# A change to a kernel

A Trainium2 kernel in raw Bass for eight cores. Each change is traced through the code before it is run; then its result is given, and at the end why.

## The inputs

The reference program's inputs, by name, type and shape, before any split over the cores:

~~~text
L0_attn_x: float32 [8, 2048, 1024]
L0_attn_wq: float32 [1024, 128]
L0_attn_wk: float32 [1024, 128]
L0_attn_wv: float32 [1024, 128]
L0_attn_wo: float32 [128, 1024]
L0_ffn_router_weight: float32 [32, 1024]
L0_ffn_router_bias: float32 [32]
L0_ffn_gate_w: float32 [32, 512, 1024]
L0_ffn_up_w: float32 [32, 512, 1024]
L0_ffn_down_w: float32 [32, 1024, 512]
L0_ffn_shared_gate_w: float32 [1024, 1024]
L0_ffn_shared_up_w: float32 [1024, 1024]
L0_ffn_shared_down_w: float32 [1024, 1024]
~~~

## The kernel

This version passes the check below. Parts that the changes do not touch are left out, as marked.

~~~python
import numpy as np
import concourse.bass as bass
import concourse.mybir as mybir
from concourse.bass_utils import run_bass_kernel_spmd
from concourse.bass import IndirectOffsetOnAxis
from contextlib import ExitStack
F32 = mybir.dt.float32
BF16 = mybir.dt.bfloat16
I32 = mybir.dt.int32
U32 = mybir.dt.uint32
AF = mybir.ActivationFunctionType
ALU = mybir.AluOpType
AX = mybir.AxisListType
SCALE_ATT = 1.0 / (128.0 ** 0.5)
NEG_BIG = -1.0e30
T = 2048
NR = 32
H, I, DH, SH_I = 1024, 512, 128, 1024
NE = NR + 2
TT = T // 128
NTW = 512
NNT = T // NTW
KC = H // 128
IC = I // 128
NSUB = NTW // 128
NSCHED = (4 * T) // 128 + 32
NL = 4
PL = NSCHED // NL
XB = 3
SEM_NAMES = (
    "s_x0", "s_x1", "s_x2", "s_x3", "s_bias", "s_w", "s_rw", "s_pool", "s_pe", "s_dve", "dv",
    "ln_mv", "ln_rs", "ln_sc", "ln_x", "ln_tr", "ln_cp", "ln_st0", "ln_st1",
    "rt_mm", "rt_sg", "rt_sel", "rt_rk", "rt_ab", "rt_r", "rt_row",
    "w_sh0", "w_sh1",
    "sh_g", "sh_u", "sh_act", "sh_mul", "sh_d", "sh_acc",
    "sp_x0", "sp_x1", "sp_x2", "sp_tr", "sp_xt",
    "sp_wg0", "sp_wg1", "sp_wg2", "sp_wg3",
    "sp_g", "sp_u", "sp_act", "sp_mul", "sp_th", "sp_ht", "sp_d", "sp_ev",
    "sp_st0", "sp_st1", "sp_st2", "sp_st3",
    "mg_ld0", "mg_ld1", "mg_acc",
    "at_pj", "at_pc", "at_sc", "at_nms", "at_ex", "at_rs", "at_tr", "at_tc",
    "at_cx", "at_cs", "at_ct", "at_cc", "at_o", "at_oc",
    "y_st",
)
class Tick:
    def __init__(self, sem):
        self.sem = sem
        self.n = 0
    def __call__(self, ins):
        ins.then_inc(self.sem, 1)
        self.n += 1
        return self.n
def build_program():
    nc = bass.Bass("TRN2", target_bir_lowering=False)
    x_in = nc.dram_tensor("x", [T, H], F32, kind="ExternalInput").ap()
    wq_in = nc.dram_tensor("wq", [H, DH], F32, kind="ExternalInput").ap()
    wk_in = nc.dram_tensor("wk", [H, DH], F32, kind="ExternalInput").ap()
    wv_in = nc.dram_tensor("wv", [H, DH], F32, kind="ExternalInput").ap()
    wo_in = nc.dram_tensor("wo", [DH, H], F32, kind="ExternalInput").ap()
    rw_in = nc.dram_tensor("rw", [128, KC * 32], F32, kind="ExternalInput").ap()
    rb_in = nc.dram_tensor("rb", [32], F32, kind="ExternalInput").ap()
    wall_in = nc.dram_tensor("wall", [NR * 128, 12288], F32, kind="ExternalInput").ap()
    wsh_in = nc.dram_tensor("wsh", [2, 128, 12288], F32, kind="ExternalInput").ap()
    y_out = nc.dram_tensor("y", [T, H], F32, kind="ExternalOutput").ap()
    xln_d = nc.dram_tensor("xln_d", [T, 1024], BF16, kind="Internal").ap()
    pout_d = nc.dram_tensor("pout_d", [4 * T, 1024], F32, kind="Internal").ap()
    ctx = ExitStack()
    S = {n: ctx.enter_context(nc.semaphore(n)) for n in SEM_NAMES}
    def sb(name, shape, dt):
        return ctx.enter_context(nc.sbuf_tensor(name, shape, dt))
    def psum(name, shape, dt):
        return ctx.enter_context(nc.psum_tensor(name, shape, dt))
    x_sb = sb("x_sb", [128, TT * 1024], F32)
    xfm = sb("xfm", [128, KC * T], BF16)
    xln = sb("xln", [128, 2 * 1024], BF16)
    wT_sb = [sb(f"wT{b}", [128, 12288], BF16) for b in range(3)]
    wL = [w[:, 0:12288] for w in wT_sb] + [xfm[:, 0:12288]]
    mgb = [wT_sb[b][:, 0:8192].bitcast(F32) for b in (0, 2)]
    xg2 = sb("xg2", [128, 1024], BF16)
    xgT = sb("xgT", [128, 2 * 1024], BF16)
    sG = sb("sG", [128, IC * NTW], BF16)
    hfm = sb("hfm", [128, IC * NTW], BF16)
    xg = [xln[:, 0:1024], xln[:, 1024:2048], xg2[:, :]]
    hb = [sG[:, 1024:1536], sG[:, 1536:2048]]
    hT = [hfm[:, 0:512], hfm[:, 512:1024]]
    qfm = wT_sb[1][:, 0 * T:1 * T]
    kfm = wT_sb[1][:, 1 * T:2 * T]
    vtm = wT_sb[1][:, 2 * T:3 * T]
    ctxfm = wT_sb[1][:, 3 * T:4 * T]
    wqb, wkb, wvb, wob = (wT_sb[1][:, 4 * T + 1024 * a:4 * T + 1024 * (a + 1)]
                          for a in range(4))
    arow2 = [xln[:, 0:T], sG[:, 0:T]]
    aT = hfm[:, 0:T]
    ctxscr = sb("ctxscr", [128, 128], BF16)
    rwT = sb("rwT", [128, KC * 32], BF16)
    bias_row = sb("bias_row", [1, 32], F32)
    bias_bc = sb("bias_bc", [128, 32], F32)
    ones1 = sb("ones1", [1, 128], F32)
    ident = sb("ident", [128, 128], BF16)
    maskc = sb("maskc", [128, 128], F32)
    bnscr = sb("bnscr", [128, 24], F32)
    mv = sb("mv", [128, 2 * TT], F32)
    rstd = sb("rstd", [128, TT], F32)
    nmrs = sb("nmrs", [128, TT], F32)
    lnt1 = sb("lnt1", [128, TT], F32)
    iota_m = sb("iota_m", [128, 128], BF16)
    iota_j = sb("iota_j", [128, NSCHED], BF16)
    tril4 = sb("tril4", [128, 16], F32)
    ones128 = sb("ones128", [128, 128], BF16)
    mx8 = sb("mx8", [128, 8 * TT], F32)
    ix8 = sb("ix8", [128, 8 * TT], U32)
    gsm = [sb(f"gsm{i}", [128, 64], F32) for i in range(4)]
    wsum = sb("wsum", [128, TT], F32)
    nti = sb("nti", [128, 32], I32)
    ntf = sb("ntf", [128, 32], F32)
    scan = [sb(f"scan{i}", [128, 48], F32) for i in range(2)]
    dhi = sb("dhi", [128, 4 * TT], BF16)
    dlo = sb("dlo", [128, 4 * TT], BF16)
    didx = sb("didx", [128, 4 * TT], I32)
    rsum = sb("rsum", [128, NSCHED], F32)
    rzero = sb("rzero", [128, NSCHED], F32)
    ATS = []
    for ci in range(2):
        ATS.append({nm: sb(f"at_{nm}{ci}", [128, wdt], F32) for nm, wdt in (
            ("part", 4), ("nm", 1), ("nms", 1), ("sum", 1), ("rinv", 1))})
    spool = sb("spool", [128, 2048], F32)
    xtail = xfm[:, 12288:16384].bitcast(F32)
    mixsc = [spool[:, 0:1024], spool[:, 1024:2048], xtail[:, 0:1024], xtail[:, 1024:2048]]
    triu128 = sb("triu128", [128, 128], BF16)
    selbf = sb("selbf", [128, 512], BF16)
    jcol = sb("jcol", [128, 1], F32)
    dst4i = sb("dst4i", [128, 4 * TT], I32)
    e4f = sb("e4f", [128, 4 * TT], F32)
    w4a = sb("w4a", [128, 4 * TT], F32)
    iota_e = sb("iota_e", [128, 32], F32)
    rowi = sb("rowi", [128, NSCHED], I32)
    srow = sb("srow", [128, NSCHED], I32)
    rq = sb("rq", [128, NSCHED], I32)
    rqf = sb("rqf", [128, NSCHED], F32)
    kval = sb("kval", [128, 4 * TT], BF16)
    idxwi = sb("idxwi", [128, NSCHED], I32)
    pGU = [psum(f"pgu{i}", [128, 512], F32) for i in range(4)]
    pD0 = psum("pd0", [128, 512], F32)
    pD1 = psum("pd1", [128, 512], F32)
    pT = psum("pt", [128, 1024], BF16)
    pXb = psum("px", [128, 1024], BF16)
    pX = pXb[:, :].bitcast(F32)
    pD = (pD0, pD1)
    pL = (pT, pXb)
    xfm3 = xfm[:, :].rearrange("p (c t) -> p c t", c=KC)
    mv2 = mv[:, :].rearrange("p (t two) -> p t two", two=2)
    wr = wT_sb[1][:, :].bitcast(F32)
    scores = wr[:, 0:512]
    sfc = wr[:, 512:1024]
    rt0 = wr[:, 1024:1536]
    rt1 = wr[:, 1536:2048]
    oh = wr[:, 2048:4096]
    prod = wr[:, 4096:6144]
    dstf = gsm[0]
    cmp_j = wr[:, 512:512 + 32 * NSCHED]
    schedf = wr[:, 3584:3584 + NSCHED]
    schede = wr[:, 3712:3712 + NSCHED]
    oha = [wT_sb[1][:, 8192 + 512 * i:8192 + 512 * (i + 1)] for i in range(2)]
    ohb = [wT_sb[1][:, 9216 + 768 * i:9216 + 768 * (i + 1)] for i in range(2)]
    pTf = pT[:, :].bitcast(F32)
    pCnt = pTf[:, 0:32]
    pR = pTf[:, 64:64 + 2 * NSCHED]
    def pe_setup(te):
        te.wait_ge(S["s_pool"], POOL_CONSTS)
        te.wait_ge(S["s_bias"], 16)
        te.matmul(pX[:, 0:32], ones1[0:1, :], bias_row[0:1, :],
                  start=True, stop=True).then_inc(S["s_pe"], 1)
        te.wait_ge(S["s_dve"], 1)
        te.wait_ge(S["s_rw"], 16)
    def pe_ln_tile(te, n, t):
        m = TT * n + t
        xl = xln[:, 1024 * (t % 2):1024 * (t % 2 + 1)]
        te.wait_ge(S["ln_x"], m + 1)
        if m >= 2:
            te.wait_ge(S["ln_cp"], m - 1)
        for kk in range(KC):
            i_ = te.transpose(pL[t % 2][:, 128 * kk:128 * (kk + 1)],
                              xl[:, 128 * kk:128 * (kk + 1)], ident[:, :])
        i_.then_inc(S["ln_tr"], 1)
    def pe_routing(te, inv):
        te.wait_ge(S["ln_cp"], TT * (2 * inv + 1))
        for t in range(TT):
            for kk in range(KC):
                i_ = te.matmul(pX[:, 32 * t:32 * (t + 1)],
                               xfm[:, T * kk + 128 * t:T * kk + 128 * (t + 1)],
                               rwT[:, 32 * kk:32 * (kk + 1)],
                               start=(kk == 0), stop=(kk == KC - 1))
        i_.then_inc(S["rt_mm"], 1)
    def pe_rank(te, inv):
        te.wait_ge(S["rt_sel"], inv + 1)
        te.wait_ge(S["rt_sg"], inv + 1)
        te.wait_ge(S["ln_cp"], TT * (2 * inv + 1))
        te.matmul(pX[:, 0:512], triu128[:, :], selbf[:, 0:512], start=True, stop=False)
        for t in range(TT - 1):
            n = TT - 1 - t
            te.matmul(pX[:, 32 * (t + 1):512].rearrange("p (n e) -> p n e", e=32), ones128[:, :],
                      selbf[:, 32 * t:32 * (t + 1)].unsqueeze(1).broadcast_to([128, n, 32]),
                      start=False, stop=(t == TT - 2))
        for t in range(TT):
            i_ = te.matmul(pCnt, ones128[:, :], selbf[:, 32 * t:32 * (t + 1)],
                           start=(t == 0), stop=(t == TT - 1))
        i_.then_inc(S["rt_rk"], 1)
    def pe_rows(te, inv, t):
        te.wait_ge(S["rt_ab"], TT * inv + t + 1)
        for k in range(4):
            i_ = te.matmul(pR, oha[t % 2][:, 128 * k:128 * (k + 1)],
                           ohb[t % 2][:, 192 * k:192 * (k + 1)],
                           start=(t == 0 and k == 0), stop=(t == TT - 1 and k == 3))
        i_.then_inc(S["rt_r"], 1)
# ... lines 215 to 249 left out
                        te.wait_ge(S["sh_acc"], 8 * blk_ + gi - 1)
                    for c in range(IC):
                        o = 8192 + 1024 * c + 512 * h2
                        i_ = te.matmul(
                            pb[:, 0:512],
                            hfm[:, NTW * c + 128 * s_:NTW * c + 128 * (s_ + 1)],
                            wT[:, o:o + 512], start=(c == 0), stop=(c == IC - 1))
                    i_.then_inc(S["sh_d"], 1)
                if a == 0 and nt == 0:
                    pe_rank(te, inv)
        te.wait_ge(S["sh_acc"], 64 * (inv + 1))
        te.wait_ge(S["rt_row"], inv + 1)
    def pe_sp_xtr(te, inv, k):
        J = NSCHED * inv + k
        te.wait_ge(S[f"sp_x{k % XB}"], 16 * ((NSCHED // XB) * inv + k // XB + 1))
        te.wait_ge(S["sp_xt"], J)
        for kk in range(KC):
            i_ = te.transpose(pT[:, 128 * kk:128 * (kk + 1)],
                              xg[k % XB][:, 128 * kk:128 * (kk + 1)], ident[:, :])
        i_.then_inc(S["sp_tr"], 1)
    def pe_sp_htr(te, inv, k):
        J = NSCHED * inv + k
        te.wait_ge(S["sp_mul"], J + 1)
        te.wait_ge(S["sp_ht"], J)
        for c in range(IC):
            i_ = te.transpose(pXb[:, 128 * c:128 * (c + 1)],
                              hb[k % 2][:, 128 * c:128 * (c + 1)], ident[:, :])
        i_.then_inc(S["sp_th"], 1)
    def pe_sp_down(te, inv, k):
        J = NSCHED * inv + k
        b = k % NL
        te.wait_ge(S["sp_ht"], J + 1)
        for h2 in range(2):
            if 2 * J + h2 >= 2:
                te.wait_ge(S["sp_ev"], 2 * J + h2 - 1)
            for c in range(IC):
                o = 8192 + 1024 * c + 512 * h2
                i_ = te.matmul(pD[h2][:, 0:512], hT[k % 2][:, 128 * c:128 * (c + 1)],
                               wL[b][:, o:o + 512], start=(c == 0), stop=(c == IC - 1))
            i_.then_inc(S["sp_d"], 1)
    def pe_sparse(te, inv):
        pe_sp_xtr(te, inv, 0)
        for k in range(NSCHED):
            J = NSCHED * inv + k
            b = k % NL
            n_ = 16 * (PL * inv + k // NL + 1)
            xT = xgT[:, 1024 * (k % 2):1024 * (k % 2 + 1)]
            te.wait_ge(S["sp_xt"], J + 1)
            te.wait_ge(S[f"sp_wg{b}"], n_)
            if k >= 2:
                te.wait_ge(S["sp_act"], J - 1)
            for kk in range(KC):
                i_ = te.matmul(pGU[k % 2][:, 0:512], xT[:, 128 * kk:128 * (kk + 1)],
                               wL[b][:, 512 * kk:512 * (kk + 1)],
                               start=(kk == 0), stop=(kk == KC - 1))
            i_.then_inc(S["sp_g"], 1)
            if k >= 1:
                pe_sp_htr(te, inv, k - 1)
            if k >= 2:
                te.wait_ge(S["sp_mul"], J - 1)
            for kk in range(KC):
                i_ = te.matmul(pGU[2 + k % 2][:, 0:512], xT[:, 128 * kk:128 * (kk + 1)],
                               wL[b][:, 4096 + 512 * kk:4096 + 512 * (kk + 1)],
                               start=(kk == 0), stop=(kk == KC - 1))
            i_.then_inc(S["sp_u"], 1)
            if k + 1 < NSCHED:
                pe_sp_xtr(te, inv, k + 1)
            if k >= 1:
                pe_sp_down(te, inv, k - 1)
        pe_sp_htr(te, inv, NSCHED - 1)
        pe_sp_down(te, inv, NSCHED - 1)
    def pe_attention(te):
        te.wait_ge(S["ln_cp"], 2 * TT)
        te.wait_ge(S["s_w"], 64)
        for w, wb_ in enumerate((wqb, wkb)):
            for nt in range(NNT):
                te.wait_ge(S["at_pc"], NNT * w + nt)
                for kk in range(KC):
                    i_ = te.matmul(pGU[w][:, 0:NTW], wb_[:, 128 * kk:128 * (kk + 1)],
                                   xfm[:, T * kk + NTW * nt:T * kk + NTW * (nt + 1)],
                                   start=(kk == 0), stop=(kk == KC - 1))
                i_.then_inc(S["at_pj"], 1)
        for tg in range(4):
            te.wait_ge(S["at_pc"], 8 + tg)
            for ts_ in range(4):
                tt_ = 4 * tg + ts_
                for kk in range(KC):
                    i_ = te.matmul(pGU[2][:, 128 * ts_:128 * (ts_ + 1)],
                                   xfm[:, T * kk + 128 * tt_:T * kk + 128 * (tt_ + 1)],
                                   wvb[:, 128 * kk:128 * (kk + 1)],
                                   start=(kk == 0), stop=(kk == KC - 1))
# ... lines 341 to 347 left out
    def pe_at_out(te, t):
        for h2 in range(2):
            m = 2 * t + h2
            if m >= 2:
                te.wait_ge(S["at_oc"], m - 1)
            te.matmul(pD[h2][:, 0:512], ctxfm[:, 128 * t:128 * (t + 1)],
                      wob[:, 512 * h2:512 * (h2 + 1)],
                      start=True, stop=True).then_inc(S["at_o"], 1)
    def pe_at_scores(te, qi):
        for j in range(qi + 1):
            bk = j // 4
            if j % 4 == 0 and qi >= 1:
                te.wait_ge(S["at_ex"], EXPS[qi - 1] + min(bk, NBK[qi - 1] - 1) + 1)
            i_ = te.matmul(pGU[bk][:, 128 * (j % 4):128 * (j % 4 + 1)],
                           qfm[:, 128 * qi:128 * (qi + 1)], kfm[:, 128 * j:128 * (j + 1)],
                           start=True, stop=True)
        i_.then_inc(S["at_sc"], 1)
# ... lines 365 to 388 left out
        for inv in range(2):
# ... lines 390 to 406 left out
    def dve_setup(v, dv):
        dv(v.memset(scan[0][:, :], 0.0))
        dv(v.memset(scan[1][:, :], 0.0))
        v.wait_ge(S["s_pe"], 1)
        v.tensor_copy(out=bias_bc[:, :], in_=pX[:, 0:32]).then_inc(S["s_dve"], 1)
        v.wait_ge(S["s_dve"], 1)
    def dve_ln(v, dv, n):
        aggr = [dv.n, dv.n]
        for t in range(TT + 1):
            if t < TT:
# ... lines 417 to 432 left out
                v.tensor_scalar(out=lnt1[:, t:t + 1], in0=mv2[:, t, 1:2], scalar1=1e-5,
                                scalar2=None, op0=ALU.add).then_inc(S["ln_mv"], 1)
            if t >= 1:
                u = t - 1
# ... lines 437 to 439 left out
                v.scalar_tensor_tensor(out=nmrs[:, u:u + 1], in0=mv2[:, u, 0:1], scalar=-1.0,
                                       in1=rstd[:, u:u + 1], op0=ALU.mult,
                                       op1=ALU.mult).then_inc(S["ln_sc"], 1)
    def dve_select(v, dv, inv):
        sfc3 = sfc.rearrange("p (g j) -> p g j", j=8)
# ... lines 445 to 449 left out
        k = dv(v.tensor_tensor(
            out=sfc_te, in0=scores.rearrange("p (t e) -> p t e", e=32),
            in1=bias_bc[:, :].unsqueeze(1).broadcast_to([128, TT, 32]), op=ALU.add))
        v.wait_ge(dv.sem, k)
        k = dv(v.tensor_reduce(out=m1, in_=sfc3, axis=AX.X, op=ALU.max))
# ... lines 455 to 458 left out
        v.wait_ge(dv.sem, k)
        dv(v.tensor_reduce(out=cnt, in_=rt0_3, axis=AX.X, op=ALU.add))
        k = dv(v.scalar_tensor_tensor(out=rt1, in0=rt0, scalar=NEG_BIG, in1=sfc,
                                      op0=ALU.mult, op1=ALU.add))
        v.wait_ge(dv.sem, k)
        dv(v.tensor_reduce(out=m2, in_=rt1_3, axis=AX.X, op=ALU.max))
        k = dv(v.tensor_scalar(out=cnt, in0=cnt, scalar1=1.5, scalar2=NEG_BIG,
                               op0=ALU.is_lt, op1=ALU.mult))
        v.wait_ge(dv.sem, k)
        k = dv(v.tensor_tensor(out=cnt, in0=cnt, in1=m1, op=ALU.add))
        v.wait_ge(dv.sem, k)
        k = dv(v.tensor_tensor(out=m2, in0=m2, in1=cnt, op=ALU.max))
        v.wait_ge(dv.sem, k)
        k = dv(v.tensor_tensor(out=gs, in0=m1, in1=m2, op=ALU.add))
        v.wait_ge(dv.sem, k)
        gs3 = gs.rearrange("p (t g) -> p t g", g=4)
# ... lines 475 to 478 left out
        dv(v.tensor_tensor(out=gt4, in0=other, in1=own, op=ALU.is_gt))
        k = dv(v.tensor_tensor(out=eq4, in0=other, in1=own, op=ALU.is_equal))
        v.wait_ge(dv.sem, k)
        k = dv(v.tensor_tensor(
            out=rt1[:, 0:256].rearrange("p (t h) -> p t h", h=16),
            in0=rt1[:, 0:256].rearrange("p (t h) -> p t h", h=16),
            in1=tril4[:, :].unsqueeze(1).broadcast_to([128, TT, 16]), op=ALU.mult))
        v.wait_ge(dv.sem, k)
        k = dv(v.tensor_tensor(out=rt0[:, 0:256], in0=rt0[:, 0:256], in1=rt1[:, 0:256],
                               op=ALU.add))
        v.wait_ge(dv.sem, k)
        k = dv(v.tensor_reduce(out=cnt, in_=rt0[:, 0:256].rearrange("p (g h) -> p g h", h=4),
                               axis=AX.X, op=ALU.add))
        v.wait_ge(dv.sem, k)
        k = dv(v.tensor_scalar(out=cnt, in0=cnt, scalar1=1.5, scalar2=None, op0=ALU.is_lt))
        v.wait_ge(dv.sem, k)
        k = dv(v.tensor_tensor(out=rt1_3, in0=sfc3,
                               in1=cnt.unsqueeze(2).broadcast_to([128, 64, 8]),
                               op=ALU.mult))
        v.wait_ge(dv.sem, k)
        for t in range(TT):
# ... lines 500 to 514 left out
        with nc.allow_low_precision(reason="sums of 0 and 1 up to 4 are exact"):
            v.tensor_reduce(out=selbf[:, :].rearrange("p (t e) -> p t e", e=32),
                            in_=oh.rearrange("p (t k e) -> p t e k", k=4, e=32),
                            axis=AX.X, op=ALU.add).then_inc(S["rt_sel"], 1)
    def dve_weigh(v, dv, inv):
        oh4 = oh.rearrange("p (t k e) -> p t k e", k=4, e=32)
        prod4 = prod.rearrange("p (t k e) -> p t k e", k=4, e=32)
        sc4 = scores.rearrange("p (t e) -> p t e", e=32).unsqueeze(2)
        k = dv(v.tensor_tensor(out=prod4, in0=oh4, in1=sc4.broadcast_to([128, TT, 4, 32]),
                               op=ALU.mult))
        v.wait_ge(dv.sem, k)
        k = dv(v.tensor_reduce(out=w4a[:, :], in_=prod.rearrange("p (c e) -> p c e", e=32),
                               axis=AX.X, op=ALU.add))
        v.wait_ge(dv.sem, k)
        k = dv(v.tensor_reduce(out=wsum[:, :],
                               in_=w4a[:, :].rearrange("p (t k) -> p t k", k=4),
                               axis=AX.X, op=ALU.add))
        v.wait_ge(dv.sem, k)
        k = dv(v.tensor_scalar(out=wsum[:, :], in0=wsum[:, :], scalar1=1e-20, scalar2=None,
                               op0=ALU.add))
        v.wait_ge(dv.sem, k)
        k = dv(v.reciprocal(out=wsum[:, :], in_=wsum[:, :]))
        v.wait_ge(dv.sem, k)
        w4_3 = w4a[:, :].rearrange("p (t k) -> p t k", k=4)
        k = dv(v.scalar_tensor_tensor(
            out=w4_3, in0=w4_3, scalar=1.25,
            in1=wsum[:, :].unsqueeze(2).broadcast_to([128, TT, 4]),
            op0=ALU.mult, op1=ALU.mult))
    def dve_place(v, dv, inv):
        v.wait_ge(S["rt_rk"], inv + 1)
        k = dv(v.tensor_scalar(out=nti[:, :], in0=pCnt, scalar1=127.0, scalar2=None,
                               op0=ALU.add))
        v.wait_ge(dv.sem, k)
        k = dv(v.tensor_scalar(out=nti[:, :], in0=nti[:, :], scalar1=7, scalar2=None,
                               op0=ALU.arith_shift_right))
        v.wait_ge(dv.sem, k)
# ... lines 551 to 553 left out
        for n, sh in enumerate((1, 2, 4, 8, 16)):
            v.wait_ge(dv.sem, k)
            src, dst = scan[n % 2], scan[(n + 1) % 2]
            k = dv(v.tensor_tensor(out=dst[:, 16:48], in0=src[:, 16:48],
                                   in1=src[:, 16 - sh:48 - sh], op=ALU.add))
        v.wait_ge(dv.sem, k)
        k = dv(v.tensor_tensor(out=ntf[:, :], in0=scan[1][:, 16:48], in1=ntf[:, :],
                               op=ALU.subtract))
        v.wait_ge(dv.sem, k)
        k = dv(v.tensor_scalar(out=ntf[:, :], in0=ntf[:, :], scalar1=128.0, scalar2=None,
                               op0=ALU.mult))
        v.wait_ge(dv.sem, k)
        k = dv(v.tensor_tensor(
            out=rt0.rearrange("p (t e) -> p t e", e=32),
            in0=pX[:, 0:512].rearrange("p (t e) -> p t e", e=32),
            in1=ntf[:, :].unsqueeze(1).broadcast_to([128, TT, 32]), op=ALU.add))
        v.wait_ge(dv.sem, k)
        k = dv(v.tensor_tensor(
            out=prod.rearrange("p (t k e) -> p t k e", k=4, e=32),
            in0=oh.rearrange("p (t k e) -> p t k e", k=4, e=32),
            in1=rt0.rearrange("p (t e) -> p t e", e=32).unsqueeze(2).broadcast_to(
                [128, TT, 4, 32]), op=ALU.mult))
        v.wait_ge(dv.sem, k)
        k = dv(v.tensor_reduce(out=dstf[:, :], in_=prod.rearrange("p (c e) -> p c e", e=32),
                               axis=AX.X, op=ALU.add))
        v.wait_ge(dv.sem, k)
        k = dv(v.tensor_copy(out=dst4i[:, :], in_=dstf[:, :]))
        v.wait_ge(dv.sem, k)
        k = dv(v.tensor_scalar(out=didx[:, :], in0=dst4i[:, :], scalar1=7, scalar2=None,
                               op0=ALU.arith_shift_right))
        v.wait_ge(dv.sem, k)
        k = dv(v.tensor_copy(out=dhi[:, :], in_=didx[:, :]))
        v.wait_ge(dv.sem, k)
        k = dv(v.tensor_scalar(out=didx[:, :], in0=dst4i[:, :], scalar1=127, scalar2=None,
                               op0=ALU.bitwise_and))
        v.wait_ge(dv.sem, k)
        k = dv(v.tensor_copy(out=dlo[:, :], in_=didx[:, :]))
        v.wait_ge(dv.sem, k)
    def dve_onehot(v, dv, inv, t):
        p = t % 2
        b4 = ohb[p].rearrange("p (k h j) -> p k h j", k=4, h=2)
        if t >= 2:
            v.wait_ge(S["rt_r"], TT * inv + t - 1)
        k = dv(v.tensor_tensor(
            out=b4[:, :, 0, :], in0=iota_j[:, :].unsqueeze(1).broadcast_to([128, 4, NSCHED]),
            in1=dhi[:, 4 * t:4 * (t + 1)].unsqueeze(2).broadcast_to([128, 4, NSCHED]),
            op=ALU.is_equal))
        dv(v.tensor_tensor(
            out=oha[p].rearrange("p (k m) -> p k m", k=4),
            in0=iota_m[:, :].unsqueeze(1).broadcast_to([128, 4, 128]),
            in1=dlo[:, 4 * t:4 * (t + 1)].unsqueeze(2).broadcast_to([128, 4, 128]),
            op=ALU.is_equal))
        v.wait_ge(dv.sem, k)
        k = dv(v.tensor_tensor(
            out=b4[:, :, 1, :], in0=b4[:, :, 0, :],
            in1=kval[:, 4 * t:4 * (t + 1)].unsqueeze(2).broadcast_to([128, 4, NSCHED]),
            op=ALU.mult))
        v.wait_ge(dv.sem, k)
        v.tensor_scalar(out=b4[:, :, 0, :], in0=b4[:, :, 0, :], scalar1=jcol[:, 0:1],
                        scalar2=None, op0=ALU.mult).then_inc(S["rt_ab"], 1)
    def dve_slots(v, dv, inv):
        v.wait_ge(S["rt_ab"], TT * (inv + 1))
        k = dv(v.tensor_tensor(
            out=cmp_j.rearrange("p (j e) -> p j e", e=32),
            in0=scan[1][:, 16:48].unsqueeze(1).broadcast_to([128, NSCHED, 32]),
            in1=iota_j[:, :].unsqueeze(2).broadcast_to([128, NSCHED, 32]), op=ALU.is_le))
        v.wait_ge(dv.sem, k)
        k = dv(v.tensor_reduce(out=schedf, in_=cmp_j.rearrange("p (j e) -> p j e", e=32),
                               axis=AX.X, op=ALU.add))
        dv(v.memset(schede, 0.0))
        v.wait_ge(dv.sem, k)
        k = dv(v.tensor_scalar(out=schedf, in0=schedf, scalar1=128.0, scalar2=jcol[:, 0:1],
                               op0=ALU.mult, op1=ALU.add))
        v.wait_ge(dv.sem, k)
        for l in range(NL):
            k = dv(v.tensor_tensor(out=schede[:, PL * l + 1:PL * (l + 1)],
                                   in0=schedf[:, PL * l + 1:PL * (l + 1)],
                                   in1=schedf[:, PL * l:PL * (l + 1) - 1], op=ALU.is_equal))
        v.wait_ge(dv.sem, k)
        dv(v.scalar_tensor_tensor(out=idxwi[:, :], in0=schede, scalar=65536.0, in1=schedf,
                                  op0=ALU.mult, op1=ALU.add))
        v.wait_ge(S["rt_r"], TT * (inv + 1))
        k = dv(v.tensor_scalar(out=rzero[:, :], in0=pR[:, NSCHED:2 * NSCHED], scalar1=0.0,
                               scalar2=100000.0, op0=ALU.is_equal, op1=ALU.mult))
        v.wait_ge(dv.sem, k)
        k = dv(v.tensor_copy(out=rq[:, :], in_=pR[:, NSCHED:2 * NSCHED]))
        v.wait_ge(dv.sem, k)
        k = dv(v.tensor_scalar(out=rq[:, :], in0=rq[:, :], scalar1=2, scalar2=None,
                               op0=ALU.arith_shift_right))
        dv(v.tensor_scalar(out=rsum[:, :], in0=pR[:, NSCHED:2 * NSCHED], scalar1=128.0,
                           scalar2=-512.0, op0=ALU.mult, op1=ALU.add))
        v.wait_ge(dv.sem, k)
        k = dv(v.tensor_copy(out=rqf[:, :], in_=rq[:, :]))
        v.wait_ge(dv.sem, k)
        dv(v.tensor_scalar(out=rqf[:, :], in0=rqf[:, :], scalar1=128.0, scalar2=-128.0,
                           op0=ALU.mult, op1=ALU.add))
        k = dv(v.tensor_tensor(out=rzero[:, :], in0=rzero[:, :], in1=pR[:, 0:NSCHED],
                               op=ALU.add))
        v.wait_ge(dv.sem, k)
        k = dv(v.tensor_tensor(out=srow[:, :], in0=rsum[:, :], in1=rzero[:, :], op=ALU.add))
        v.wait_ge(dv.sem, k)
        v.tensor_tensor(out=rowi[:, :], in0=rqf[:, :], in1=rzero[:, :],
                        op=ALU.add).then_inc(S["rt_row"], 1)
    def dve_shared(v, dv, inv):
        for a in range(2):
            for nt in range(NNT):
                blk_ = (2 * inv + a) * NNT + nt
                for c in range(IC):
                    i = IC * blk_ + c
                    if a == 0 and nt in (1, 2):
                        for t in range(8 * nt - 8 + 2 * c, 8 * nt - 6 + 2 * c):
                            dve_onehot(v, dv, inv, t)
                    v.wait_ge(S["sh_u"], i + 1)
                    v.wait_ge(S["sh_act"], i + 1)
                    if c == 0 and blk_ >= 1:
                        v.wait_ge(S["sh_d"], 8 * blk_)
                    v.tensor_mul(out=hfm[:, NTW * c:NTW * (c + 1)],
                                 in0=pGU[2 * (c % 2) + 1][:, 0:NTW],
                                 in1=sG[:, NTW * c:NTW * (c + 1)]).then_inc(S["sh_mul"], 1)
                for gi in range(2 * NSUB):
                    D = 8 * blk_ + gi
                    t_tile = NSUB * nt + gi // 2
                    h2 = gi % 2
                    xsub = x_sb[:, 1024 * t_tile + 512 * h2:1024 * t_tile + 512 * (h2 + 1)]
                    v.wait_ge(S["sh_d"], D + 1)
                    if a == 1:
                        v.wait_ge(S["sh_acc"], D - 31)
                    v.scalar_tensor_tensor(out=xsub, in0=pD[gi % 2][:, 0:512], scalar=0.5,
                                           in1=xsub, op0=ALU.mult,
                                           op1=ALU.add).then_inc(S["sh_acc"], 1)
                if a == 0 and nt == 0:
                    dve_weigh(v, dv, inv)
# ... lines 686 to 688 left out
    def dve_sp_xt(v, inv, k):
        J = NSCHED * inv + k
        v.wait_ge(S["sp_tr"], J + 1)
        if k >= 2:
            v.wait_ge(S["sp_u"], J - 1)
        v.tensor_copy(out=xgT[:, 1024 * (k % 2):1024 * (k % 2 + 1)],
                      in_=pT[:, 0:1024]).then_inc(S["sp_xt"], 1)
    def dve_sp_ht(v, inv, k):
        J = NSCHED * inv + k
        v.wait_ge(S["sp_th"], J + 1)
        if k >= 2:
            v.wait_ge(S["sp_d"], 2 * (J - 1))
        v.tensor_copy(out=hT[k % 2], in_=pXb[:, 0:512]).then_inc(S["sp_ht"], 1)
    def dve_sparse(v, inv):
        dve_sp_xt(v, inv, 0)
        for k in range(NSCHED):
            J = NSCHED * inv + k
            q = k % 2
            if k >= 1:
                dve_sp_ht(v, inv, k - 1)
            v.wait_ge(S["sp_u"], J + 1)
            v.wait_ge(S["sp_act"], J + 1)
            if k >= 2:
                v.wait_ge(S["sp_th"], J - 1)
            v.tensor_mul(out=hb[q], in0=pGU[2 + q][:, 0:512],
                         in1=sG[:, 512 * q:512 * (q + 1)]).then_inc(S["sp_mul"], 1)
            if k + 1 < NSCHED:
                dve_sp_xt(v, inv, k + 1)
        dve_sp_ht(v, inv, NSCHED - 1)
    def dve_merge(v, inv, t):
        xt = x_sb[:, 1024 * t:1024 * (t + 1)]
        b = t % 2
        v.wait_ge(S[f"mg_ld{b}"], 16 * ((TT // 2) * inv + t // 2 + 1))
        for k in range(4):
            M = 4 * t + k
            if 4 * TT * inv + M >= 1:
                v.wait_ge(S["mg_acc"], 4 * TT * inv + M)
            v.scalar_tensor_tensor(out=xt, in0=mgb[b][:, 1024 * k:1024 * (k + 1)],
                                   scalar=w4a[:, M:M + 1], in1=xt, op0=ALU.mult,
                                   op1=ALU.add).then_inc(S["mg_acc"], 1)
    def dve_attention(v, dv):
        for i in range(12):
# ... lines 731 to 745 left out
    def dve_at_add(v, t):
        for h2 in range(2):
            xsub = x_sb[:, 1024 * t + 512 * h2:1024 * t + 512 * (h2 + 1)]
            v.wait_ge(S["at_o"], 2 * t + h2 + 1)
            v.tensor_add(out=xsub, in0=xsub, in1=pD[h2][:, 0:512]).then_inc(S["at_oc"], 1)
    def dve_at_soft(v, dv, qi):
        nb = NBK[qi]
        AT = ATS[qi % 2]
# ... lines 754 to 764 left out
        v.tensor_scalar(out=AT["nms"][:, :], in0=AT["nm"][:, :], scalar1=SCALE_ATT,
                        scalar2=None, op0=ALU.mult).then_inc(S["at_nms"], 1)
        v.wait_ge(S["at_ex"], EXPS[qi + 1])
        k = dv(v.reduce_sum(out=AT["sum"][:, :], in_=arow2[qi % 2][:, 0:128 * (qi + 1)],
# ... lines 769 to 771 left out
    def dve_at_ctx(v, qi):
        AT = ATS[qi % 2]
# ... lines 774 to 780 left out
        v.tensor_scalar(out=ctxscr[:, :], in0=pX[:, 0:128], scalar1=AT["rinv"][:, 0:1],
                        scalar2=None, op0=ALU.mult).then_inc(S["at_cs"], 1)
        v.wait_ge(S["at_ct"], qi + 1)
        v.tensor_copy(out=ctxfm[:, 128 * qi:128 * (qi + 1)],
                      in_=pT[:, 0:128]).then_inc(S["at_cc"], 1)
    def dve_program(v):
        dv = Tick(S["dv"])
        dve_setup(v, dv)
        for inv in range(2):
# ... lines 790 to 823 left out
    def act_routing(s, inv):
        s.wait_ge(S["rt_mm"], inv + 1)
        s.activation(out=scores, in_=pX[:, 0:32 * TT],
                     func=AF.Sigmoid).then_inc(S["rt_sg"], 1)
    def act_shared(s, inv):
        for i in range(32 * inv, 32 * (inv + 1)):
            c = i % 4
            s.wait_ge(S["sh_g"], i + 1)
            if i >= 4:
                s.wait_ge(S["sh_mul"], i - 3)
            s.activation(out=sG[:, NTW * c:NTW * (c + 1)], in_=pGU[2 * (c % 2)][:, 0:NTW],
                         func=AF.Silu).then_inc(S["sh_act"], 1)
    def act_sp_ev(s, inv, k):
        J = NSCHED * inv + k
        q = k % 4
        for h2 in range(2):
            s.wait_ge(S["sp_d"], 2 * J + h2 + 1)
            if k >= 4:
                s.wait_ge(S[f"sp_st{q}"], 16 * ((NSCHED // 4) * inv + k // 4))
            s.copy(out=mixsc[q][:, 512 * h2:512 * (h2 + 1)],
                   in_=pD[h2][:, 0:512]).then_inc(S["sp_ev"], 1)
    def act_sparse(s, inv):
        for k in range(NSCHED):
            J = NSCHED * inv + k
            q = k % 2
            s.wait_ge(S["sp_g"], J + 1)
            if k >= 2:
                s.wait_ge(S["sp_mul"], J - 1)
            s.activation(out=sG[:, 512 * q:512 * (q + 1)], in_=pGU[q][:, 0:512],
                         func=AF.Silu).then_inc(S["sp_act"], 1)
            if k >= 1:
                act_sp_ev(s, inv, k - 1)
        act_sp_ev(s, inv, NSCHED - 1)
    def act_attention(s):
        for qi in range(TT):
            AT = ATS[qi % 2]
# ... lines 860 to 871 left out
    def act_program(s):
        for inv in range(2):
            act_ln(s, 2 * inv)
            act_routing(s, inv)
            act_shared(s, inv)
            act_sparse(s, inv)
            if inv == 0:
                act_ln(s, 1)
                act_attention(s)
    def pool_setup(g):
        g.dma_start(out=rwT[:, :], in_=rw_in).then_inc(S["s_rw"], 16)
        g.wait_ge(S["s_x1"], 16)
        for a in range(2):
            g.dma_start(out=wT_sb[2 * a][:, :], in_=wsh_in[a]).then_inc(S[f"w_sh{a}"], 16)
        n = Tick(S["s_pool"])
        n(g.memset(ident[:, :], 0.0))
        n(g.memset(maskc[:, :], 0.0))
        n(g.memset(triu128[:, :], 0.0))
        n(g.memset(ones1[:, :], 1.0))
        n(g.memset(ones128[:, :], 1.0))
        n(g.memset(tril4[:, :], 1.0))
        n(g.iota(iota_m[:, :], [[1, 128]], base=0, channel_multiplier=0,
                 allow_small_or_imprecise_dtypes=True))
        n(g.iota(iota_j[:, :], [[1, NSCHED]], base=0, channel_multiplier=0,
                 allow_small_or_imprecise_dtypes=True))
        n(g.iota(jcol[:, :], [[1, 1]], base=0, channel_multiplier=1,
                 allow_small_or_imprecise_dtypes=True))
        n(g.iota(iota_e[:, :], [[1, 32]], base=0, channel_multiplier=0,
                 allow_small_or_imprecise_dtypes=True))
        n(g.memset(wT_sb[1][:, :], 0.0))
        n(g.memset(xg2[:, :], 0.0))
        n(g.iota(kval[:, :], [[1, 4 * TT]], base=4, channel_multiplier=0,
                 allow_small_or_imprecise_dtypes=True))
        g.wait_ge(S["s_pool"], n.n)
        n(g.affine_select(out=ident[:, :], in_=ident[:, :], compare_op=ALU.not_equal,
                          fill=1.0, base=0, pattern=[[-1, 128]], channel_multiplier=1))
        n(g.affine_select(out=maskc[:, :], in_=maskc[:, :], compare_op=ALU.is_ge,
                          fill=NEG_BIG, base=0, pattern=[[-1, 128]], channel_multiplier=1))
        n(g.affine_select(out=tril4[:, :], in_=tril4[:, :], compare_op=ALU.is_gt,
                          fill=0.0, base=0, pattern=[[1, 4], [-1, 4]], channel_multiplier=0))
        n(g.affine_select(out=triu128[:, :], in_=triu128[:, :], compare_op=ALU.is_ge,
                          fill=1.0, base=0, pattern=[[-1, 128]], channel_multiplier=1))
        g.wait_ge(S["s_pool"], n.n)
    def pool_sp_x(g, inv, k, bound):
        b = k % XB
        j = PL * (k % NL) + k // NL
        if k >= XB:
            g.wait_ge(S["sp_tr"], NSCHED * inv + k - XB + 1)
        g.indirect_dma_start(
            out=xg[b], out_offset=None, in_=xln_d,
            in_offset=IndirectOffsetOnAxis(rowi[:, j:j + 1], 0),
            bounds_check=bound["tok"], oob_is_err=False).then_inc(S[f"sp_x{b}"], 16)
    def pool_sp_w(g, k, bound):
        b = k % NL
        j = PL * b + k // NL
        g.indirect_dma_start(
            out=wL[b], out_offset=None, in_=wall_in,
            in_offset=IndirectOffsetOnAxis(idxwi[:, j:j + 1], 0),
            bounds_check=bound["wc"], oob_is_err=False).then_inc(S[f"sp_wg{b}"], 16)
    def pool_sp_out(g, inv, k, bound):
        j = PL * (k % NL) + k // NL
        g.wait_ge(S["sp_ev"], 2 * (NSCHED * inv + k + 1))
        g.indirect_dma_start(
            out=pout_d, out_offset=IndirectOffsetOnAxis(srow[:, j:j + 1], 0),
            in_=mixsc[k % 4], in_offset=None, bounds_check=bound["out"],
            oob_is_err=False).then_inc(S[f"sp_st{k % 4}"], 16)
    def pool_sparse(g, inv, bound):
        g.wait_ge(S["rt_row"], inv + 1)
        for p in range(2):
            g.wait_ge(S[f"ln_st{p}"], 16 * (TT // 2) * (inv + 1))
        for k in range(XB):
            pool_sp_x(g, inv, k, bound)
        for k in range(NL):
            if k == 0:
                g.wait_ge(S["sh_d"], 64 * inv + 32)
            elif k == 2:
                g.wait_ge(S["sh_d"], 64 * inv + 64)
            pool_sp_w(g, k, bound)
        pool_sp_x(g, inv, XB, bound)
        for m in range(NSCHED):
            J = NSCHED * inv + m
            if m + NL < NSCHED:
                pool_sp_x(g, inv, m + NL, bound)
            if m >= 1:
                if m - 1 + NL < NSCHED:
                    g.wait_ge(S["sp_d"], 2 * J)
                    pool_sp_w(g, m - 1 + NL, bound)
                pool_sp_out(g, inv, m - 1, bound)
        pool_sp_out(g, inv, NSCHED - 1, bound)
        if inv == 0:
            for w_in, w_sb_ in ((wq_in, wqb), (wk_in, wkb), (wv_in, wvb)):
                g.dma_start(out=w_sb_,
                            in_=w_in.rearrange("(c p) d -> p c d",
                                               p=128)).then_inc(S["s_w"], 16)
            g.dma_start(out=wob, in_=wo_in).then_inc(S["s_w"], 16)
            g.wait_ge(S["mg_acc"], 4 * TT)
            for a in range(2):
                g.dma_start(out=wT_sb[2 * a][:, :],
                            in_=wsh_in[a]).then_inc(S[f"w_sh{a}"], 16)
    def pool_program(g):
        pool_setup(g)
        bound = {"out": g.to_reg(4 * T - 1), "tok": g.to_reg(T - 1),
                 "wc": g.to_reg(NR * 128 - 1)}
        for inv in range(2):
            pool_sparse(g, inv, bound)
    def sp_ln(sy, n):
        for t in range(TT):
            p = t % 2
            sy.wait_ge(S["ln_x"], TT * n + t + 1)
            if n == 2 and t == 0:
                sy.wait_ge(S["sp_tr"], NSCHED)
            sy.dma_start(out=xln_d[128 * t:128 * (t + 1), :],
                         in_=xln[:, 1024 * p:1024 * (p + 1)]).then_inc(S[f"ln_st{p}"], 16)
    def sp_merge(sy, inv):
        for q in range(4):
            sy.wait_ge(S[f"sp_st{q}"], 16 * (NSCHED // 4) * (inv + 1))
        for t in range(TT):
            b = t % 2
            if t >= 2:
                sy.wait_ge(S["mg_acc"], 4 * (TT * inv + t - 1))
            sy.dma_start(out=mgb[b].rearrange("p (k f) -> p k f", k=4),
                         in_=pout_d[512 * t:512 * (t + 1), :].rearrange(
                             "(k p) f -> p k f", p=128)).then_inc(S[f"mg_ld{b}"], 16)
            if inv == 1 and t >= 2:
                sp_y(sy, t - 2)
        if inv == 1:
            for t in (TT - 2, TT - 1):
                sy.wait_ge(S["mg_acc"], 4 * (TT + t + 1))
                sp_y(sy, t)
    def sp_y(sy, t):
        sy.dma_start(out=y_out[128 * t:128 * (t + 1), :],
                     in_=x_sb[:, 1024 * t:1024 * (t + 1)]).then_inc(S["y_st"], 16)
    def sp_program(sy):
        sy.dma_start(out=bias_row[:, :],
                     in_=rb_in.rearrange("(o e) -> o e", o=1)).then_inc(S["s_bias"], 16)
        for q in range(4):
            sy.dma_start(out=x_sb[:, 4096 * q:4096 * (q + 1)],
                         in_=x_in[512 * q:512 * (q + 1), :].rearrange(
                             "(t p) f -> p t f", p=128)).then_inc(S[f"s_x{q}"], 16)
        for inv in range(2):
            sp_ln(sy, 2 * inv)
            sp_merge(sy, inv)
        sy.wait_ge(S["y_st"], 16 * TT)
    POOL_CONSTS = 17
    NBK = [(qi + 4) // 4 for qi in range(TT)]
    EXPS = [sum(NBK[:qi]) for qi in range(TT + 1)]
    NTG = [(qi + 8) // 8 for qi in range(TT)]
    TGS = [sum(NTG[:qi]) for qi in range(TT + 1)]
    with nc.Block() as blk:
        @blk.sync
        def _(eng):
            sp_program(eng)
        @blk.tensor
        def _(eng):
            pe_program(eng)
        @blk.vector
        def _(eng):
            dve_program(eng)
        @blk.scalar
        def _(eng):
            act_program(eng)
        @blk.gpsimd
        def _(eng):
            pool_program(eng)
    ctx.close()
    return nc
def _fold(w):
    e, k, n = w.shape
    return w.reshape(e, k // 128, 128, n).transpose(0, 2, 1, 3).reshape(e, 128, -1)
def _weights(gate, up, down):
    return np.concatenate([_fold(w.transpose(0, 2, 1)) for w in (gate, up, down)], axis=2)
def kernel(**inputs):
# ... lines 1044 to 1049 left out
    common = {
        "wq": a["L0_attn_wq"], "wk": a["L0_attn_wk"], "wv": a["L0_attn_wv"],
        "wo": a["L0_attn_wo"], "rb": a["L0_ffn_router_bias"],
        "rw": _fold(a["L0_ffn_router_weight"].T[None])[0],
        "wsh": _weights(sg, su, sd),
    }
    common["wall"] = wall.reshape(NR * 128, 12288)
    common = {k: np.ascontiguousarray(v) for k, v in common.items()}
    x = np.ascontiguousarray(a["L0_attn_x"])
# ... lines 1059 to 1062 left out
~~~

## The check

Each version is built for the chip and then run in the instruction-level simulator with its race detector on. The run must end, and the outputs must be finite and agree with the reference within bounds. A version can fail by a data race, a semaphore race, a deadlock, NaN or inf, wrong values, a read of memory that it has not written, or a refusal by the build. The simulator fills memory that was never written with NaN and refuses most reads of bytes that still belong to an earlier tile. The race detector takes semaphore waits and drains, with what follows from them, as order. Queue order serves between TensorE's matmuls and transposes, except in the row-tile case below; on another engine it does not order a compute instruction's write after an earlier compute instruction's read, whatever the distance. It also counts as data races, when nothing orders them, two engines on one PSUM bank and 32-partition quadrant, reads included; two matmuls from different row tiles of one tiling mode into one bank and quadrant; and two Pool instructions in which different Q7 cores both read or both write the same 16 partitions, the cores being counted from each operand's start partition. A wait on an engine's compute instruction covers its earlier compute instructions. Most reads of SBUF or PSUM bytes last written under another tensor's name are refused, padding included.

## Change 1, to the kernel above

~~~diff
--- before.py
+++ after.py
@@ -25,17 +25,18 @@
 NSUB = NTW // 128
 NSCHED = (4 * T) // 128 + 32
 NL = 4
+NCACHE = (7, 20)
 PL = NSCHED // NL
 XB = 3
 SEM_NAMES = (
     "s_x0", "s_x1", "s_x2", "s_x3", "s_bias", "s_w", "s_rw", "s_pool", "s_pe", "s_dve", "dv",
     "ln_mv", "ln_rs", "ln_sc", "ln_x", "ln_tr", "ln_cp", "ln_st0", "ln_st1",
     "rt_mm", "rt_sg", "rt_sel", "rt_rk", "rt_ab", "rt_r", "rt_row",
-    "w_sh0", "w_sh1",
+    "w_sh0", "w_sh1", "w_cv",
     "sh_g", "sh_u", "sh_act", "sh_mul", "sh_d", "sh_acc",
     "sp_x0", "sp_x1", "sp_x2", "sp_tr", "sp_xt",
     "sp_wg0", "sp_wg1", "sp_wg2", "sp_wg3",
-    "sp_g", "sp_u", "sp_act", "sp_mul", "sp_th", "sp_ht", "sp_d", "sp_ev",
+    "sp_wc0", "sp_wc1", "sp_wc2", "sp_wc3", "sp_g", "sp_u", "sp_act", "sp_mul", "sp_th", "sp_ht", "sp_d", "sp_ev",
     "sp_st0", "sp_st1", "sp_st2", "sp_st3",
     "mg_ld0", "mg_ld1", "mg_acc",
     "at_pj", "at_pc", "at_sc", "at_nms", "at_ex", "at_rs", "at_tr", "at_tc",
@@ -62,6 +63,7 @@
     wall_in = nc.dram_tensor("wall", [NR * 128, 12288], F32, kind="ExternalInput").ap()
     wsh_in = nc.dram_tensor("wsh", [2, 128, 12288], F32, kind="ExternalInput").ap()
     y_out = nc.dram_tensor("y", [T, H], F32, kind="ExternalOutput").ap()
+    wcache = nc.dram_tensor("wcache", [NCACHE[1] * 128, 12288], BF16, kind="Internal").ap()
     xln_d = nc.dram_tensor("xln_d", [T, 1024], BF16, kind="Internal").ap()
     pout_d = nc.dram_tensor("pout_d", [4 * T, 1024], F32, kind="Internal").ap()
     ctx = ExitStack()
@@ -133,6 +135,7 @@
     e4f = sb("e4f", [128, 4 * TT], F32)
     w4a = sb("w4a", [128, 4 * TT], F32)
     iota_e = sb("iota_e", [128, 32], F32)
+    idxci = sb("idxci", [128, NSCHED], I32)
     rowi = sb("rowi", [128, NSCHED], I32)
     srow = sb("srow", [128, NSCHED], I32)
     rq = sb("rq", [128, NSCHED], I32)
@@ -630,8 +633,14 @@
                                    in0=schedf[:, PL * l + 1:PL * (l + 1)],
                                    in1=schedf[:, PL * l:PL * (l + 1) - 1], op=ALU.is_equal))
         v.wait_ge(dv.sem, k)
-        dv(v.scalar_tensor_tensor(out=idxwi[:, :], in0=schede, scalar=65536.0, in1=schedf,
-                                  op0=ALU.mult, op1=ALU.add))
+        k = dv(v.scalar_tensor_tensor(out=schede, in0=schede, scalar=65536.0, in1=schedf,
+                                      op0=ALU.mult, op1=ALU.add))
+        v.wait_ge(dv.sem, k)
+        k = dv(v.tensor_scalar(out=schedf, in0=schedf, scalar1=128.0 * NCACHE[inv],
+                               scalar2=65536.0, op0=ALU.is_lt, op1=ALU.mult))
+        dv(v.tensor_copy(out=idxci[:, :], in_=schede))
+        v.wait_ge(dv.sem, k)
+        dv(v.tensor_tensor(out=idxwi[:, :], in0=schede, in1=schedf, op=ALU.add))
         v.wait_ge(S["rt_r"], TT * (inv + 1))
         k = dv(v.tensor_scalar(out=rzero[:, :], in0=pR[:, NSCHED:2 * NSCHED], scalar1=0.0,
                                scalar2=100000.0, op0=ALU.is_equal, op1=ALU.mult))
@@ -921,9 +930,21 @@
             out=xg[b], out_offset=None, in_=xln_d,
             in_offset=IndirectOffsetOnAxis(rowi[:, j:j + 1], 0),
             bounds_check=bound["tok"], oob_is_err=False).then_inc(S[f"sp_x{b}"], 16)
-    def pool_sp_w(g, k, bound):
+    def pool_convert(g, lo, hi):
+        for e in range(lo, hi):
+            g.dma_start(out=wcache[128 * e:128 * (e + 1), :],
+                        in_=wall_in[128 * e:128 * (e + 1), :]).then_inc(S["w_cv"], 16)
+    def pool_sp_c(g, k, bound, inv):
         b = k % NL
         j = PL * b + k // NL
+        g.indirect_dma_start(
+            out=wL[b], out_offset=None, in_=wcache[0:128 * NCACHE[inv], :],
+            in_offset=IndirectOffsetOnAxis(idxci[:, j:j + 1], 0),
+            bounds_check=bound["ca"], oob_is_err=False).then_inc(S[f"sp_wc{b}"], 16)
+    def pool_sp_w(g, k, bound, inv):
+        b = k % NL
+        j = PL * b + k // NL
+        g.wait_ge(S[f"sp_wc{b}"], 16 * (PL * inv + k // NL + 1))
         g.indirect_dma_start(
             out=wL[b], out_offset=None, in_=wall_in,
             in_offset=IndirectOffsetOnAxis(idxwi[:, j:j + 1], 0),
@@ -937,17 +958,21 @@
             oob_is_err=False).then_inc(S[f"sp_st{k % 4}"], 16)
     def pool_sparse(g, inv, bound):
         g.wait_ge(S["rt_row"], inv + 1)
+        bound["ca"] = bound["ca%d" % inv]
         for p in range(2):
             g.wait_ge(S[f"ln_st{p}"], 16 * (TT // 2) * (inv + 1))
         for k in range(XB):
             pool_sp_x(g, inv, k, bound)
+        g.wait_ge(S["w_cv"], 16 * NCACHE[inv])
         for k in range(NL):
             if k == 0:
                 g.wait_ge(S["sh_d"], 64 * inv + 32)
             elif k == 2:
                 g.wait_ge(S["sh_d"], 64 * inv + 64)
-            pool_sp_w(g, k, bound)
+            pool_sp_c(g, k, bound, inv)
         pool_sp_x(g, inv, XB, bound)
+        for k in range(NL):
+            pool_sp_w(g, k, bound, inv)
         for m in range(NSCHED):
             J = NSCHED * inv + m
             if m + NL < NSCHED:
@@ -955,8 +980,10 @@
             if m >= 1:
                 if m - 1 + NL < NSCHED:
                     g.wait_ge(S["sp_d"], 2 * J)
-                    pool_sp_w(g, m - 1 + NL, bound)
+                    pool_sp_c(g, m - 1 + NL, bound, inv)
                 pool_sp_out(g, inv, m - 1, bound)
+                if m - 1 + NL < NSCHED:
+                    pool_sp_w(g, m - 1 + NL, bound, inv)
         pool_sp_out(g, inv, NSCHED - 1, bound)
         if inv == 0:
             for w_in, w_sb_ in ((wq_in, wqb), (wk_in, wkb), (wv_in, wvb)):
@@ -968,10 +995,13 @@
             for a in range(2):
                 g.dma_start(out=wT_sb[2 * a][:, :],
                             in_=wsh_in[a]).then_inc(S[f"w_sh{a}"], 16)
+            pool_convert(g, NCACHE[0], NCACHE[1])
     def pool_program(g):
         pool_setup(g)
+        pool_convert(g, 0, NCACHE[0])
         bound = {"out": g.to_reg(4 * T - 1), "tok": g.to_reg(T - 1),
-                 "wc": g.to_reg(NR * 128 - 1)}
+                 "wc": g.to_reg(NR * 128 - 1), "ca0": g.to_reg(NCACHE[0] * 128 - 1),
+                 "ca1": g.to_reg(NCACHE[1] * 128 - 1)}
         for inv in range(2):
             pool_sparse(g, inv, bound)
     def sp_ln(sy, n):
~~~

### Trace

1. The hunks, in order.
- `NCACHE = (7, 20)`; new semaphores `w_cv` and `sp_wc0` to `sp_wc3`.
- DRAM `wcache`, [2560, 12288] BF16, Internal.
- SBUF `idxci`, [128, 96] I32.
- `dve_slots`: `schede` and `schedf` are rewritten in place, and `idxci` and `idxwi` come from them.
- Pool: `pool_convert` fills `wcache`; `pool_sp_c` gathers from it into `wL[b]`; `pool_sp_w` first waits on `sp_wc{b}`.
- `pool_sparse`: `bound["ca"]`, a `w_cv` wait, four c gathers, x slot 3, then four w gathers. In the loop the order is c, out, w.
- `pool_program`: conversion of experts 0..6 at the start and two more bound registers; the conversion of 7..19 is at the end of inv 0 in `pool_sparse`.

2. Space. The large tensors are `x_sb` 65536, `xfm` 32768, three `wT` 73728, `xln` 4096, `xg2` 2048, `xgT` 4096, `sG` 4096, `hfm` 4096: 190464 bytes per partition. The rest before the change, `spool` 8192 included, comes to about 20004, total 210468. With `idxci` (384) it is 210852; rounding the ten tiny `at_` tensors and `jcol` to 32 bytes gives about 211136. The Trainium skill's SBUF page gives about 208 KiB usable, 212992, so roughly 1.8 KiB remains. `wcache` is 63 MB of DRAM, and five more semaphores on a list of some 75 stay below the 256 on the core, of which some are reserved.

3. Index arithmetic. Before the edit `schedf` is 128·e + p and `schede` is 0 or 1. Now `schede` = 65536·repeat + 128e + p. Then `schedf` becomes 65536 where 128e + p < 128·NCACHE, which holds exactly when e < NCACHE, since p ≤ 127.
- Expert 3, fresh, inv 0, p = 5: `idxci` = 389 ≤ 895, loaded from the cache; `idxwi` = 65925 > 4095, skipped.
- Expert 10, fresh, inv 0: `idxci` = 1285 > 895, skipped; `idxwi` = 1285, loaded.
- A repeat: both indices are at least 65536, both skipped, and the lane keeps its weights.
- An unused slot, e = 32: 4096 + p is above 2559 and above 4095, so both are skipped as intended.
The largest sum, below 136000, is exact in fp32. Each fresh expert is therefore loaded exactly once.

4. Are the DVE steps ordered? The in-place write to `schede` follows a wait on the last `is_equal`, which also covers the memset and the other lanes' compares. `v.wait_ge(dv.sem, k)` after it precedes both the `is_lt` write to `schedf` (its reader has finished) and the copy into `idxci`. The next wait covers the `is_lt`, before `idxwi` reads `schedf`. The copy and the add only share a read of `schede`. Float inputs with an I32 output are the form that `rowi` already uses. All of them precede the instruction that increments `rt_row`, and Pool waits for `rt_row` before any gather, so both index tables are complete and `wT_sb[1]`, which holds `schede`, is free of DVE reads.

5. Could inv 1 overwrite `idxci` under an inv 0 gather? Pool waits on `sp_wc{b}` for every c before issuing the matching w; PE waits on `sp_wg{b}`, and `sp_d`, `sp_ev`, `sp_st`, `mg_ld` and the merge follow before DVE's next pass. `sp_merge` waits for all four `sp_st` totals. That chain orders the rewrite after all 96 gathers.

6. Cache filling. `in_=wall_in[...]` is F32 and `out=wcache[...]` BF16, both in DRAM, issued from Pool; the Trainium skill's DMA page makes a cast SWDGE only, which this is. Neither end is PSUM. First batch: 7 DMAs, `w_cv` reaches 112, and the wait is 16·7 = 112. No further conversion has been issued then, so the full count cannot be made up of other increments. Second batch: 13 more, total 320; the inv 1 wait is 16·20 = 320. Again every increment is needed.

7. Does a gather reach unwritten cache rows? Inv 0 uses `wcache[0:896, :]` with bound 895; rows 0..895 are exactly the seven converted blocks. Inv 1 uses 2560 rows and bound 2559, all written after 320. The second conversion writes rows 896 onward, disjoint from the inv 0 slice, and comes after every inv 0 gather was waited for. `bound["ca"]` is set at each `pool_sparse` entry before use.

8. Two DMAs write `wL[b]` for one slot. Ordering by queue would not serve, as the DMA page warns that DMAs through the same engine are not ordered. Here `g.wait_ge(S[f"sp_wc{b}"], 16 * (PL * inv + k // NL + 1))` stands between them. Lane 0: k = 0 waits 16, k = 4 waits 32, k = 92 waits 384; inv 1 starts at 16·25 = 400. Each lane issues one c per such value and the next only after the wait, so no increments mix.

9. Does c overwrite weights still in use? For slot m+3, `sp_d >= 2*J` precedes it, J = 96·inv + m. At m = 1, slot 4 reuses lane 0 after `sp_d` 2, both halves of slot 0's down. At m = 50, slot 53 (lane 1) follows slot 49's down; at m = 92, slot 95 follows slot 91's. Gate and up of that slot precede its down on PE. For the initial four, `sh_d` 32 precedes `wT0` and 64 precedes `wT2`, and `wL[3]`, `xfm`, is taken after those; the waits stayed with c, ahead of w. PE waits only on `sp_wg{b}`, but w is issued after c has completed, so that wait covers both writers.

10. Deadlock through the reordering? `pool_sp_x` for slot 3 now stands before the first w and waits `sp_tr` 1 in inv 0. `pe_sparse` opens with `pe_sp_xtr(0)`, needing `sp_x0` but no weights; `sh_d` 64 and `rt_row` are reached without sparse weights. All four w are then issued before slot 4's x waits `sp_tr` 2, which needs slot 0's gate and up. In iteration m, out(m-1) waits `sp_ev` 2J, requiring PE trip k = m; slot m's w was issued at iteration m-3, and x for slot m+1 also earlier. So putting out ahead of w(m+3) makes no cycle. At m = 93 and later the c and w pair is skipped by the same test, and outs proceed. ACT's reuse of `mixsc` at slot k waits only on out(k-4).

11. End of inv 0. The attention weights go into `wT_sb[1]` after out(95), hence after all downs. The second conversion touches only DRAM and follows the shared reloads; nothing waits for it but inv 1's gather. Parts of `dve_shared`, `pe_shared` and `pe_program` are left out; the verdict does not lean on them.

12. Weighing. No fault appears. Values should match, since the cached path rounds F32 to BF16 once, like the direct one. The riskiest access is the pair of gathers into one `wL[b]`, closed by the `sp_wc{b}` wait in `pool_sp_w`. Remaining risk lies in the builder's handling of the DRAM-to-DRAM cast and the space margin. The forecast is a pass.

Verdict before the run: it passes the check (chance of passing: 87 in 100).

### Result

The version passed the check.

## Why change 1 passed

A near version failed with a data race:

~~~text
RaceCondition: Single-core race (core 0)
WRITE(wT0) without proper synchronization with prior op WRITE(wT0) that updates sp_wg0 to 16, but this WRITE only waited on sp_wg0 >= 0. Both are SDMA packets (numbered per (queue, engine) ring, over the whole run, in the order their producers registered them): prior is packets on SWDGE queue 0 (qPoolDynamic) engines 0,1,2,3,4,5,6,7,8,9,10,11,12,13,14,15 (#13 on engine 0); current is packets on SWDGE queue 0 (qPoolDynamic) engines 0,1,2,3,4,5,6,7,8,9,10,11,12,13,14,15 (#14 on engine 0): same ring (engine 0), but no packet from #13 up to (not including) #14 carries DMB or WB, and a bit on the l [cut]
[cut]
~~~

From that version to this one (the hunks that bear on the fault; 2 others are left out):

~~~diff
--- before.py
+++ after.py
@@ -37,5 +37,5 @@
     "sp_x0", "sp_x1", "sp_x2", "sp_tr", "sp_xt",
     "sp_wg0", "sp_wg1", "sp_wg2", "sp_wg3",
-    "sp_g", "sp_u", "sp_act", "sp_mul", "sp_th", "sp_ht", "sp_d", "sp_ev",
+    "sp_wc0", "sp_wc1", "sp_wc2", "sp_wc3", "sp_g", "sp_u", "sp_act", "sp_mul", "sp_th", "sp_ht", "sp_d", "sp_ev",
     "sp_st0", "sp_st1", "sp_st2", "sp_st3",
     "mg_ld0", "mg_ld1", "mg_acc",
@@ -296,5 +296,5 @@
             J = NSCHED * inv + k
             b = k % NL
-            n_ = 32 * (PL * inv + k // NL + 1)
+            n_ = 16 * (PL * inv + k // NL + 1)
             xT = xgT[:, 1024 * (k % 2):1024 * (k % 2 + 1)]
             te.wait_ge(S["sp_xt"], J + 1)
@@ -935,11 +935,15 @@
             g.dma_start(out=wcache[128 * e:128 * (e + 1), :],
                         in_=wall_in[128 * e:128 * (e + 1), :]).then_inc(S["w_cv"], 16)
-    def pool_sp_w(g, k, bound):
+    def pool_sp_c(g, k, bound, inv):
         b = k % NL
         j = PL * b + k // NL
         g.indirect_dma_start(
-            out=wL[b], out_offset=None, in_=wcache,
+            out=wL[b], out_offset=None, in_=wcache[0:128 * NCACHE[inv], :],
             in_offset=IndirectOffsetOnAxis(idxci[:, j:j + 1], 0),
-            bounds_check=bound["ca"], oob_is_err=False).then_inc(S[f"sp_wg{b}"], 16)
+            bounds_check=bound["ca"], oob_is_err=False).then_inc(S[f"sp_wc{b}"], 16)
+    def pool_sp_w(g, k, bound, inv):
+        b = k % NL
+        j = PL * b + k // NL
+        g.wait_ge(S[f"sp_wc{b}"], 16 * (PL * inv + k // NL + 1))
         g.indirect_dma_start(
             out=wL[b], out_offset=None, in_=wall_in,
~~~

Each slot now has two gathers into the same `wL[b]`: one from `wcache`, one from `wall_in`. That pair is the weakest place. `pool_sp_w` opens with `g.wait_ge(S[f"sp_wc{b}"], 16 * (PL * inv + k // NL + 1))`, so the second gather is issued only after the first has its full count. For lane 0 the waits are 16, 32, up to 384, then 400 at the start of inv 1, with one c per value.

The near version put both gathers in one `pool_sp_w`, both incrementing `sp_wg{b}`, with PE waiting for multiples of 32 and nothing between the writes. Its message names the pair: a WRITE(wT0) that brings `sp_wg0` to 16, and the next one, which waited only for `sp_wg0 >= 0`, on the same ring with no barrier packet. The passing version gives c its own `sp_wc{b}`, waits on it, and returns PE to multiples of 16.

The rule is in the message, and the DMA skill page agrees: two DMAs through one engine are not ordered; a wait on the first one's completion semaphore before the second is issued orders them. By the printed index arithmetic the two gathers fetch disjoint sets of rows, so they need not write the same bytes; the detector still reported the two writes of `wT0`. Whether the near version harms a chip: not run.

The trace in hindsight. Step 8 decided it: it refused queue order for the two gathers and closed the pair with the `sp_wc{b}` wait, with counts 16, 32, 384 and 400 that recount correctly. Step 9 carried it through to PE, whose `sp_wg{b}` wait covers both writers because w is issued after c has landed. Step 2's bytes recount to 210852, or 211136 with the small tensors rounded. The result settles its doubts about the space margin and about the builder accepting the DRAM-to-DRAM cast. Step 11 names left-out code but rests nothing on it.

To carry over. When a change adds a second DMA into a buffer that another DMA on the same queue has just been sent to, look for a wait on the first one's full completion count before the second is issued; a consumer's wait for the sum of both does not order the two writes.
